# A change to a kernel

A Trainium2 kernel in raw Bass. Each change is traced through the code before it is run; then its result is given, and at the end why.

## The inputs

From the reference program:

~~~python
kernel_name = 'mk_vit_tower_d1_tok_img768_r4_6ebbcb'
~~~

The reference program's inputs, by name, type and shape:

~~~text
x: float32 [32, 3, 96, 96]
L0_tok_W: float32 [192, 768]
L0_tok_b: float32 [192]
L0_attn_w_norm1: float32 [192]
L0_attn_W_in: float32 [384, 192]
L0_attn_W_gate: float32 [384, 192]
L0_attn_W_xproj: float32 [128, 384]
L0_attn_W_dt: float32 [384, 96]
L0_attn_b_dt: float32 [384]
L0_attn_A_log: float32 [384, 16]
L0_attn_D_skip: float32 [384]
L0_attn_W_out: float32 [192, 384]
L0_attn_w_ffn_norm: float32 [192]
L0_attn_W_up: float32 [512, 192]
L0_attn_W_gate_ffn: float32 [512, 192]
L0_attn_W_down: float32 [192, 512]
L0_ffn_scale: float32 [192]
L0_ffn_gate_w: float32 [16, 192]
L0_ffn_gate_b: float32 [16]
L0_ffn_w1: float32 [16, 192, 384]
L0_ffn_b1: float32 [16, 384]
L0_ffn_w2: float32 [16, 192, 192]
L0_ffn_b2: float32 [16, 192]
~~~

## The kernel

This version passes the check below. Parts that the changes do not touch are left out, as marked.

~~~python
from contextlib import ExitStack
import numpy as np
import concourse.bass as bass
import concourse.mybir as mybir
F32 = mybir.dt.float32
F32R = mybir.dt.float32r
ALU = mybir.AluOpType
ACT = mybir.ActivationFunctionType
AX = mybir.AxisListType
P = 128
IMAGES, TOKENS_PER_IMAGE = 32, 36
CHUNK_IMAGES = 8
CHUNKS = IMAGES // CHUNK_IMAGES
T = CHUNK_IMAGES * TOKENS_PER_IMAGE
PATCH_DIM, HIDDEN, INNER, STATES, DT_RANK, FFN_DIM = 768, 192, 384, 16, 96, 512
REST = HIDDEN - P
EXPERTS, TOP_K, EXPERT_DIM = 16, 4, 192
KP = PATCH_DIM // P
NJ = INNER // P
# ... lines 20 to 23 left out
UNITS = 3 * PAIRS
PAIR_COLS = 6 * P
LIMIT, ALPHA = 7.0, 1.702
PAD_LOGIT = -3.0e38
MIX_ROWS = 32 + EXPERTS
DOWNS = 3 * (UNITS // 2)
CUTS = (4, 7, 7, 7, 7)
NC = len(CUTS)
TOKENS = tuple(n * TOKENS_PER_IMAGE for n in CUTS)
BEGIN = tuple(sum(TOKENS[:c]) for c in range(NC))
TM = max(TOKENS)
HM = TM // 2
ROW_TILES = 2
STEPS_PER_BLOCK = STATES // 2
SCAN_STEPS = NJ * STEPS_PER_BLOCK
C_PAIRS = STATES // 2
FILL_SLOTS, A_SLOTS, STATE_SLOTS, READ_SLOTS = 2, 3, 3, 3
HID_TILES = 8
ROUTE_SLOTS = 4
FACTOR_SLOTS = 2
EMBED_PARTS = KP // 2
# ... lines 45 to 51 left out
        self.sem, self.per_cut, self.unit = semaphore, per_cut, unit
    def at(self, cut, k):
        return (cut * self.per_cut + k) * self.unit
def stored_pieces(c):
    out, at, end = [], BEGIN[c], BEGIN[c] + TOKENS[c]
# ... lines 57 to 66 left out
def before_scan():
    turns = [[("embed", k)] for k in range(EMBED_PARTS)]
    turns[-1] += [("embedded", 0)]
    turns += [[("mean", 0)], [("center", 0), ("square", 0)], [("variance", 0)], [("roots", 0), ("power", 0)],
              [("diagonal", 0)], [("spread", 0)], [("scale", 0)]]
    for j in range(NJ):
        turns += [[("inproj", j), ("gate", j)], [("z", j)]]
    turns += [[("xproj", 0), ("dt_in", 0)], [("bc_copy", 0), ("bc_high", 0)],
              [("bc_low", 0), ("delta", 0), ("delta_abs", 0)], [("delta_max", 0)], [("delta", 1), ("delta_abs", 1)],
              [("delta_max", 1), ("delta_exp", 0), ("factor", 0)]]
    for k in range(FACTORS):
        turns.append([("poly", k)] + ([("factor", k + 1)] if k + 1 < FACTORS else []))
    return turns + [[("log1p", 0), ("drive", 0)]]
def c_turns():
    return [[("c_spread", p), ("c_copy", p)] for p in range(C_PAIRS)]
def after_scan():
    turns = [[("outproj", 0)], [("outproj", 1)], [("y1_add", 0), ("square2", 0)], [("variance2", 0)],
             [("roots2", 0), ("power2", 0)], [("diagonal2", 0)], [("spread2", 0)], [("scale2", 0)]]
    for k in range(NF):
        turns += [[("ffn_up", k), ("ffn_tanh", k)], [("ffn_product", k)]]
    return turns + [[("down", 0)], [("down", 1)], [("h1", 0)], [("mean3", 0)], [("center3", 0), ("square3", 0)],
                    [("variance3", 0)], [("roots3", 0), ("power3", 0)], [("diagonal3", 0)], [("spread3", 0)],
                    [("scale3", 0), ("t_high", 0)], [("t_low", 0)]]
def expert_turns():
    unit_turns = []
    for un in range(UNITS):
        first, second = [("x_gate", un)], [("x_linear", un), ("x_min", un), ("x_tanh", un)]
        if un:
            first += [("x_copy", un - 1), ("x_act", un - 1), ("x_clip", un - 1), ("x_glu", un - 1)]
            second += [("x_scale", un - 1)]
        unit_turns += [first, second]
    last = UNITS - 1
    unit_turns += [[("x_copy", last), ("x_act", last), ("x_clip", last), ("x_glu", last)], [("x_scale", last)]]
    turns = [[("x_logits", 0)], [("x_topk", 0)], [("x_exp", 0)] + unit_turns[0],
             [("x_route", 0), ("x_min", 0), ("x_tanh", 0)], [("x_turn", 0)], [("x_mix", 0)],
             [("x_linear", 0)], [("x_start", 0)]] + unit_turns[2:]
    out, downs, ready = [], 0, []
    for n, turn in enumerate(turns):
        out.append(list(turn))
        for step, un in turn:
            if step == "x_scale" and un % 2:
                ready += [(n + 2, 3 * (un // 2) + k) for k in range(3)]
        room = 2 if len(ready) > 3 else 1
        while ready and room and ready[0][0] <= n:
            out[-1].append(("x_down", ready.pop(0)[1]))
            downs += 1
            room -= 1
    while ready:
        out.append([("x_down", ready.pop(0)[1])])
        downs += 1
    assert downs == DOWNS
    return out + [[("x_finish", 0)]]
def of_cut(c, turns):
    return [[(c, *step) for step in turn] for turn in turns]
# ... lines 121 to 156 stand in the diff
            elif c + 1 < NC:
                out += [(c + 1, "decay", 0), (c + 1, "fill", 0)]
            out.append((c, "drive_b", i))
            j, r = divmod(i - 2, STEPS_PER_BLOCK)
            if i > 2 and r == 0:
                out.append((c, "y", j - 1))
            if i == 2 and c:
                out.append((c - 1, "y", NJ - 1))
                after += of_cut(c - 1, after_scan())
# ... lines 166 to 177 stand in the diff
            elif c:
                out.append((c - 1, "collect", SCAN_STEPS - 2 + i))
    last = NC - 1
    out += [(last, "collect", SCAN_STEPS - 2), (last, "collect", SCAN_STEPS - 1), (last, "y", NJ - 1)]
# ... lines 182 to 193 stand in the diff
              identity, out_main, out_rest):
    ORDER = schedule()
    with ExitStack() as ctx:
        def sb(name, shape, dt=F32):
            return ctx.enter_context(nc.sbuf_tensor(name, shape, dt))
# ... lines 199 to 202 left out
        w_embed = sb("w_embed", [P, KP, 2 * P])
        w_in = sb("w_in", [P, 2, INNER])
        w_in_rest = sb("w_in_rest", [P, 2, INNER])
        w_xproj = sb("w_xproj", [P, NJ, P])
        w_dt = sb("w_dt", [DT_RANK, INNER])
# ... lines 208 to 226 left out
        at, first = {}, 0
        for name, n in (("embed_b", 2), ("norm1", 2), ("norm2", 2), ("norm3", 2), ("dt_b", NJ),
# ... lines 229 to 231 left out
        def col(name, k):
            return vec[:, at[name] + k:at[name] + k + 1]
        h0s = sb("h0s", [P, 3, 2, TM])
        y1s = sb("y1s", [P, 3, 2, TM])
        zs = sb("zs", [P, 2, NJ, TM])
        dts = sb("dts", [P, 2, NJ, TM])
        us = sb("us", [P, 2, NJ, TM])
        bc_parts = sb("bc_parts", [P, 2, TM], F32R)
        c_all = sb("c_all", [P, STATES, TM])
        x_patch = sb("x_patch", [P, KP, TM])
        centered = sb("centered", [P, 2, TM])
        squares = sb("squares", [P, 2, TM])
        normed = squares
        roots_1 = sb("roots_1", [HM, 2, 2 * ROW_TILES])
        diag_1 = sb("diag_1", [HM, 2 * ROW_TILES, HM])
        dt_in = sb("dt_in", [DT_RANK, TM])
# ... lines 248 to 254 stand in the diff
        decay_rows = read[0:NJ * GROUPS_PER_BLOCK, 0, 0:P]
        y = sb("y", [P, NJ, TM])
        squares2 = sb("squares2", [P, 2, TM])
# ... lines 258 to 260 left out
        ffn = sb("ffn", [P, NF, TM])
        ffn_tanhs = sb("ffn_tanhs", [P, TM])
        ffn_gate = sb("ffn_gate", [P, TM])
        centered3 = ffn[:, 0:2, :]
        t_in = sb("t_in", [P, 2, TM])
        t_high = sb("t_high", [P, 2, TM], F32R)
        t_low = sb("t_low", [P, 2, TM], F32R)
        base = sb("base", [P, 2, TM])
# ... lines 269 to 275 left out
        mix_w = sb("mix_w", [P, TM])
        mix_half = sb("mix_half", [EXPERTS, TM])
        route_rows = sb("route_rows", [P, ROUTE_SLOTS, TM])
        hid = sb("hid", [P, HID_TILES, TM])
        result = sb("result", [P, 2 * TM])
        HALF = PAIR_COLS // 2
        w1 = sb("w1", [P, 2, 3, PAIR_COLS], F32R)
        scratch = sb("scratch", [P, max(9 * TM, 3 * 2 * HALF)])
        w1_raw = scratch[:, 0:3 * 2 * HALF].rearrange("p (b a n) -> p b a n", b=3, a=2)
        def piece(n):
            return scratch[:, n * TM:(n + 1) * TM]
# ... lines 287 to 290 left out
        pre = bank("pre")[:, 0, :]
        post = bank("post")[:, 0, :]
# ... lines 293 to 295 left out
        mix_rows = [nc.dram_tensor(f"mix_rows{k}", [EXPERTS, TM], F32).ap() for k in range(2)]
# ... lines 297 to 308 left out
        decay_exp = signal("decay_exp", 0)
# ... lines 310 to 314 left out
        patches_in = signal("patches_in", 0)
        pe_embed = signal("pe_embed", 1)
        embedded = signal("embedded", 2)
        pe_mean = signal("pe_mean", 1)
        is_centered = signal("is_centered", 1)
        squared = signal("squared", 1)
        pe_var = signal("pe_var", 1)
        root_raised = signal("root_raised", 1)
        root_taken = signal("root_taken", 1)
        root_spread = signal("root_spread", 1)
        pe_root = signal("pe_root", 1)
        norm_ready = signal("norm_ready", 2)
        pe_in = signal("pe_in", NJ)
        tanh_ready = signal("tanh_ready", NJ)
        z_ready = signal("z_ready", NJ)
        pe_xproj = signal("pe_xproj", 1)
        dt_in_ready = signal("dt_in_ready", 1)
        bc_copied = signal("bc_copied", 1)
# ... lines 333 to 342 left out
        c_ready = signal("c_ready", C_PAIRS)
# ... lines 344 to 395 left out
        def run(steps):
            for c, step, i in ORDER:
                if step in steps:
                    steps[step](c, i)
        raw_decay = result[:, 2 * P:2 * P + NJ * GROUPS_PER_BLOCK]
        raw_state = result[0:64, 0:2 * P].rearrange("p (k n) -> p k n", k=2)
        def tok(c):
# ... lines 403 to 408 stand in the diff
            return tile[:, i % tile.shape[1], 0:2 * tok(c)]
        def by_state(ap):
            return ap.rearrange("p (k t) -> p k t", k=2)
        def over_images(ap):
            return ap.rearrange("p (n l) -> p n l", l=TOKENS_PER_IMAGE)[:, :, 1:TOKENS_PER_IMAGE]
        def states_of(i):
            j, r = divmod(i, STEPS_PER_BLOCK)
            return j, 2 * r
        def twice(ap):
            return ap.unsqueeze(1).to_broadcast([P, 2, ap.shape[1]])
        EMBED_LOADS = ((vec[:, :], vectors), (mean_ones[:, :], ones_mean),
                       (ident[:, :], identity), (raw_decay, decay_log))
        SSM_LOADS = ((w_in[:, :, :], in_w), (w_in_rest[0:REST, :, :], in_w_rest),
                     (w_xproj[:, :, :], xproj_w), (raw_state, state_pick),
                     (w_dt[:, :], dt_w))
# ... lines 424 to 429 left out
        def _(sp):
            def patch_rows(c):
                return [(slice(a, a + n), patches[(chunk - 1) % CHUNKS][:, :, f:f + n])
                        for a, chunk, f, n in stored_pieces(c)]
            def load_raw(n):
                e, part = divmod(n, 2)
                sp.dma_start(w1_raw[:, n % 3, :, :], expert_w1[e][:, :, part * HALF:(part + 1) * HALF])\
                    .then_inc(w1_raw_in[n % 3].sem, 16)
            def split_w1(_, n):
                if n >= 3:
                    sp.wait_ge(w1_low_done.sem, 2 * (n - 2))
                if n >= 4 and n % 2 == 0:
                    e = n // 2 - 2
                    sp.dma_start(w1_store[e], w1[:, e % 2, :, :].bitcast(F32)).then_inc(w1_stored[e % 2].sem, 16)
                if n >= 3:
                    load_raw(n)
                if n == 2 * PAIRS - 1:
                    for e in (PAIRS - 2, PAIRS - 1):
                        sp.wait_ge(w1_low_done.sem, 2 * (2 * e + 2))
                        sp.dma_start(w1_store[e], w1[:, e % 2, :, :].bitcast(F32))\
                            .then_inc(w1_stored[e % 2].sem, 16)
                    for k in range(2):
                        sp.wait_ge(w1_stored[k].sem, 16 * PAIRS // 2)
# ... lines 453 to 459 stand in the diff
            def load_route(c, un):
                pair_, k = divmod(un, 3)
                slot = un % ROUTE_SLOTS
                for part in range(2):
                    e = 2 * pair_ + (k if k < 2 else part)
                    sp.dma_start(route_rows[part * REST:(part + 1) * REST, slot, 0:tok(c)],
                                 mix_rows[c % 2][e:e + 1, 0:tok(c)].to_broadcast([REST, tok(c)]))\
                        .then_inc(route_in[slot].sem, 16)
            def x_linear(c, un):
                e = un // 3
                if un % 3 == 2 and (e + 2 < PAIRS or c + 1 < NC):
                    sp.wait_ge(pe_linear.sem, pe_linear.at(c, un + 1))
                    sp.dma_start(w1[:, e % 2, :, :].bitcast(F32), w1_store[(e + 2) % PAIRS])\
                        .then_inc(w1_in[e % 2].sem, 16)
            def x_start(c, _):
                sp.wait_ge(mix_halved.sem, mix_halved.at(c, 1))
                sp.dma_start(mix_rows[c % 2][:, 0:tok(c)], mix_half[:, 0:tok(c)]).then_inc(mix_kept.sem, 16)
                sp.wait_ge(mix_kept.sem, mix_kept.at(c, 1))
                for un in range(ROUTE_SLOTS):
                    load_route(c, un)
            def x_scale(c, un):
                if un + ROUTE_SLOTS < UNITS:
                    sp.wait_ge(hid_ready.sem, hid_ready.at(c, un + 1))
                    load_route(c, un + ROUTE_SLOTS)
            def x_finish(c, _):
                sp.wait_ge(result_part.sem, result_part.at(c, 1))
                for a, chunk, f, n in stored_pieces(c):
                    sp.dma_start(out_main[chunk][:, f:f + n], result[:, a:a + n]).then_inc(stored.sem, 16)
                sp.wait_ge(result_part.sem, result_part.at(c, 3))
                for a, chunk, f, n in stored_pieces(c):
                    sp.dma_start(out_rest[chunk][:, f:f + n], result[0:REST, TM + a:TM + a + n])\
                        .then_inc(stored.sem, 16)
            ((cols, rows),) = patch_rows(0)
            for n in range(EMBED_PARTS):
                k = slice(2 * n, 2 * n + 2)
                sp.dma_start(w_embed[:, k, :], embed_w[:, k, :]).then_inc(first_tiles[n].sem, 16)
                sp.dma_start(x_patch[:, k, cols], rows[:, k, :]).then_inc(first_tiles[n].sem, 16)
            for dst, src in EMBED_LOADS:
# ... lines 498 to 503 stand in the diff
            for j in range(NJ):
                sp.dma_start(decay[:, j, :], decay_rows[P // D8 * j:P // D8 * (j + 1), :]
                             .rearrange("a (b n) -> a b n", n=STATES)).then_inc(load_decay.sem, 16)
            sp.wait_ge(constants.sem, 1)
            for dst, src in LATE_LOADS:
                sp.dma_start(dst, src).then_inc(load_late.sem, 16)
            run({"split_w1": split_w1, "embedded": embedded_, "x_start": x_start, "x_scale": x_scale,
                 "x_linear": x_linear, "x_finish": x_finish})
            sp.wait_ge(patches_in.sem, 16 * loads_until(NC - 1))
            sp.wait_ge(stored.sem, 16 * stores_until(NC - 1))
        @block.tensor
        def _(pe):
            def mm(out, lhsT, rhs, start, stop, shared=False):
                return nc.tensor.matmul(out, lhsT, rhs, start=start, stop=stop, skip_group_check=shared)
# ... lines 518 to 529 stand in the diff
            def feature_mean(out, x, c, done):
                mm(out, mean_ones[:, :], x[:, 0, 0:tok(c)], True, False)
                mm(out, mean_rest[:, :], x[:, 1, 0:tok(c)], False, True).then_inc(done.sem, 1)
            def mean(c, _):
                if not c:
# ... lines 535 to 541 stand in the diff
            def token_means(bank_, x, c, done):
                h = tok(c) // 2
                for i in range(ROW_TILES):
                    o = bank_[0:h, i:i + 1]
                    mm(o, x[:, 0, h * i:h * (i + 1)], mean_ones[:, 0:1], True, False)
                    last = mm(o, x[:, 1, h * i:h * (i + 1)], mean_rest[:, 0:1], False, True)
                last.then_inc(done.sem, 1)
            def spread_roots(bank_, diag, n, c, done):
                h = tok(c) // 2
                out = bank_[:, 0:n * ROW_TILES * h].rearrange("p (k t) -> p k t", t=h)
# ... lines 552 to 561 stand in the diff
            def inproj(c, j):
                if j == 0:
                    if not c:
                        pe.wait_ge(load_ssm.sem, 16 * len(SSM_LOADS))
                        pe.wait_ge(in_halved.sem, 1)
# ... lines 567 to 578 stand in the diff
                    pe.wait_ge(dt_in_ready.sem, dt_in_ready.at(c, 1))
                    pe.wait_ge(bc_copied.sem, bc_copied.at(c, 1))
# ... lines 581 to 587 stand in the diff
                return mm(out, lhsT, bc_parts[:, c % 2, 0:tok(c)], True, True)
            def c_spread(c, p):
                if not c and p == 0:
                    pe.wait_ge(picks_rounded.sem, 1)
                if p == 0:
                    pe.wait_ge(bc_low_done.sem, bc_low_done.at(c, 1))
                    pe.wait_ge(v_max.sem, v_max.at(c, NJ))
# ... lines 595 to 601 stand in the diff
                    pe.wait_ge(bc_low_done.sem, bc_low_done.at(c, 1))
                if i >= FILL_SLOTS:
                    pe.wait_ge(scanned.sem, scanned.at(c, i - FILL_SLOTS + 1))
                elif c:
                    pe.wait_ge(scanned.sem, scanned.at(c - 1, SCAN_STEPS - FILL_SLOTS + i + 1))
                for k in range(2):
                    last = pick(half(fills[:, i % FILL_SLOTS, :], c, k), 0, 2 * i % STATES + k, c)
                last.then_inc(pe_b.sem, 1)
            def collect(c, i):
                j, r = divmod(i, STEPS_PER_BLOCK)
# ... lines 612 to 614 left out
                for k in range(2):
                    last = mm(half(y_sum, c, 0), ident[:, :], half(read[:, i % READ_SLOTS, :], c, k),
                              r == 0 and k == 0, r == STEPS_PER_BLOCK - 1 and k == 1)
                last.then_inc(pe_y.sem, 1)
            def outproj(c, m):
# ... lines 620 to 625 stand in the diff
                for j in range(NJ):
                    last = mm(half(post, c, m), w_out[:, j, m * P:(m + 1) * P], y[:, j, 0:tok(c)],
                              j == 0, j == NJ - 1)
                if m:
                    last.then_inc(pe_out.sem, 1)
            def variance2(c, _):
                pe.wait_ge(squared2.sem, squared2.at(c, 1))
                token_means(post, squares2, c, pe_var2)
            def spread2(c, _):
                pe.wait_ge(root_spread2.sem, root_spread2.at(c, 1))
                spread_roots(post, diag_2, 1, c, pe_root2)
            def ffn_up(c, k):
# ... lines 638 to 641 left out
                two_tiles(half(post, c, 0), w_ffn, w_ffn_rest, 0, k, normed2, c)
                two_tiles(half(post, c, 1), w_ffn, w_ffn_rest, 1, k, normed2, c).then_inc(pe_ffn.sem, 1)
            def down(c, m):
                if m == 0:
                    pe.wait_ge(ffn_ready.sem, ffn_ready.at(c, NF))
                for k in range(NF):
                    last = mm(half(post, c, m), w_down[:, k, m * P:(m + 1) * P], ffn[:, k, 0:tok(c)],
                              k == 0, k == NF - 1)
                if m:
                    last.then_inc(pe_down.sem, 1)
            def mean3(c, _):
                pe.wait_ge(h1_ready.sem, h1_ready.at(c, 1))
                feature_mean(half(post, c, 0), h0s[:, c % 3], c, pe_mean3)
            def variance3(c, _):
                pe.wait_ge(squared2.sem, squared2.at(c, 2))
                token_means(post, squares2, c, pe_var2)
            def spread3(c, _):
                pe.wait_ge(root_spread2.sem, root_spread2.at(c, 2))
                spread_roots(post, diag_2, 2, c, pe_root2)
            def x_logits(c, _):
# ... lines 662 to 667 left out
                for i in range(ROW_TILES):
                    o = gate_up[0:h, EXPERTS * i:EXPERTS * (i + 1)]
                    mm(o, t_in[:, 0, h * i:h * (i + 1)], w_router[:, :], True, False)
                    last = mm(o, t_in[:, 1, h * i:h * (i + 1)], w_router_rest[:, :], False, True)
                last.then_inc(pe_logits.sem, 1)
            def x_turn(c, _):
# ... lines 674 to 677 left out
                for i in range(ROW_TILES):
                    last = nc.tensor.transpose(linear_up[0:EXPERTS, h * i:h * (i + 1)], route[0:h, i, :],
                                               ident[0:h, 0:h])
                last.then_inc(pe_mix.sem, 1)
# ... lines 682 to 689 left out
            def experts_up(bank_, e, first, c):
                cols = slice(first, first + P)
# ... lines 692 to 696 left out
                mm(o, w[:, 0, :], low[:, 0, :], False, False)
                mm(o, w[:, 2, :], high[:, 1, :], False, False)
                return mm(o, w[:, 2, :], low[:, 1, :], False, True)
# ... lines 700 to 717 left out
            def x_down(c, n):
# ... lines 719 to 723 left out
                if part < 2:
                    un = first + part
                    mm(half(sums, c, 0), w2[:, un, 0:P], hid[:, un % HID_TILES, 0:tok(c)], False,
                       un == UNITS - 1, True)
                else:
                    for k in range(2):
                        last = mm(half(sums, c, 1)[k * REST:(k + 1) * REST, :], w2[:, first + k, P:HIDDEN],
                                  hid[:, (first + k) % HID_TILES, 0:tok(c)], False, last_pair, True)
                    last.then_inc(pe_hid.sem, 1)
            run({"embed": embed, "mean": mean, "variance": variance, "spread": spread, "inproj": inproj,
                 "xproj": xproj, "delta": delta, "c_spread": c_spread, "fill": fill, "collect": collect,
# ... lines 735 to 738 left out
        def _(act):
            def activate(out, in_, func, **kw):
                return nc.scalar.activation(out, in_, func, **kw)
            def embedded_(c, _):
                if c >= 3:
# ... lines 744 to 750 stand in the diff
                activate(squares[:, :, 0:tok(c)], centered[:, :, 0:tok(c)], ACT.Square).then_inc(squared.sem, 1)
                if not c:
                    act.wait_ge(decay_turned.sem, 1)
# ... lines 754 to 763 stand in the diff
                act.wait_ge(bc_copied.sem, bc_copied.at(c, 1))
                activate(bc_parts[0:32, c % 2, 0:tok(c)], bc[:, 0:tok(c)], ACT.Copy).then_inc(bc_high_done.sem, 1)
# ... lines 766 to 772 stand in the diff
                e = sp_exp[:, :, 0:tok(c)]
                activate(e, e, ACT.Exp, scale=-1.0).then_inc(exp_ready.sem, 1)
            def factor(c, k):
# ... lines 776 to 779 left out
                activate(factors[:, k % FACTOR_SLOTS, :, 0:tok(c)], sp_exp[:, :, 0:tok(c)], ACT.Square,
                         bias=shifts[:, k:k + 1]).then_inc(factor_ready.sem, 1)
            def c_copy(c, p):
# ... lines 783 to 789 stand in the diff
                        act.wait_ge(decay_ready.sem, 1)
                    act.wait_ge(poly_done.sem, poly_done.at(c, POLY_STEPS))
                if i >= A_SLOTS:
# ... lines 793 to 796 left out
                for k in range(2):
                    last = activate(over_images(half(a_bar[:, i % A_SLOTS, :], c, k)),
                                    over_images(dts[:, c % 2, j, 0:tok(c)]), ACT.Exp,
                                    scale=decay[:, j, n + k:n + k + 1])
                last.then_inc(decayed.sem, 1)
            def split_w1(_, n):
                e, part = divmod(n, 2)
                cols = slice(part * HALF, (part + 1) * HALF)
# ... lines 805 to 807 left out
                activate(w1[:, e % 2, 0, cols], w1_raw[:, n % 3, 0, :], ACT.Copy)
                activate(w1[:, e % 2, 2, cols], w1_raw[:, n % 3, 1, :], ACT.Copy).then_inc(w1_high_done.sem, 1)
            def square2(c, _):
                act.wait_ge(y1_added.sem, y1_added.at(c, 1))
                activate(squares2[:, :, 0:tok(c)], y1s[:, c % 3, :, 0:tok(c)], ACT.Square).then_inc(squared2.sem, 1)
            def ffn_tanh(c, k):
                act.wait_ge(pe_ffn.sem, pe_ffn.at(c, k + 1))
                activate(ffn_tanhs[:, 0:tok(c)], half(post, c, 0), ACT.Tanh, scale=0.5).then_inc(tanh_ready2.sem, 1)
            def square3(c, _):
                act.wait_ge(is_centered3.sem, is_centered3.at(c, 1))
                activate(squares2[:, :, 0:tok(c)], centered3[:, :, 0:tok(c)], ACT.Square).then_inc(squared2.sem, 1)
            def t_high_copy(c, _):
# ... lines 820 to 822 left out
                activate(t_high[:, :, 0:tok(c)], t_in[:, :, 0:tok(c)], ACT.Copy).then_inc(t_high_ready.sem, 1)
            def x_exp(c, _):
                act.wait_ge(route_steps.sem, route_steps.at(c, 6))
                r = route[0:tok(c) // 2, :, :]
                activate(r, r, ACT.Exp).then_inc(route_exp.sem, 1)
            def x_mix(c, _):
                act.wait_ge(pe_mix.sem, pe_mix.at(c, 1))
                activate(mix_w[0:EXPERTS, 0:tok(c)], half(linear_up, c, 0)[0:EXPERTS], ACT.Copy)\
# ... lines 831 to 834 left out
                activate(mix_half[:, 0:tok(c)], mix_w[0:EXPERTS, 0:tok(c)], ACT.Copy, scale=0.5)\
                    .then_inc(mix_halved.sem, 1)
            def x_copy(c, un):
# ... lines 838 to 840 left out
                activate(l_raw[un % 2][:, 0:tok(c)], half(linear_up, c, 0), ACT.Identity, bias=col("b1_linear", un))\
                    .then_inc(linear_copied.sem, 1)
            def x_tanh(c, un):
# ... lines 844 to 846 left out
                activate(g_tanh[:, 0:tok(c)], g_min[un % 2][:, 0:tok(c)], ACT.Tanh, scale=ALPHA / 2)\
# ... lines 848 to 850 left out
            run({"embedded": embedded_, "square": square, "gate": gate, "dt_in": dt_in_copy, "bc_high": bc_high,
                 "delta_abs": delta_abs, "delta_exp": delta_exp, "factor": factor, "c_copy": c_copy,
                 "decay": decay_step, "split_w1": split_w1, "square2": square2, "ffn_tanh": ffn_tanh,
                 "square3": square3, "t_high": t_high_copy, "x_exp": x_exp, "x_mix": x_mix, "x_copy": x_copy,
                 "x_tanh": x_tanh})
        @block.vector
# ... lines 857 to 863 stand in the diff
                v = bank_[0:h, 0:ROW_TILES]
                dve.tensor_scalar(root[0:h, 0, 0:ROW_TILES], v, ln_eps, None, ALU.add)
                dve.tensor_scalar(root[0:h, 0, ROW_TILES:], v, 1.0 + rms_eps, ln_eps * rms_eps, ALU.mult, ALU.add)\
                    .then_inc(done.sem, 1)
            def make_diagonal(root, diag, n, c, done):
                h, n = tok(c) // 2, n * ROW_TILES
                dve.tensor_tensor(diag[0:h, 0:n, 0:h], ident[0:h, 0:h].unsqueeze(1).to_broadcast([h, n, h]),
                                  root[0:h, 1, 0:n].unsqueeze(2).to_broadcast([h, n, h]), ALU.mult)\
# ... lines 872 to 878 stand in the diff
            def scale(c, _):
# ... lines 880 to 896 stand in the diff
                                  bc_parts[0:32, c % 2, 0:tok(c)].bitcast(F32), ALU.subtract)\
                    .then_inc(bc_low_done.sem, 1)
            def delta_max(c, part):
# ... lines 900 to 906 stand in the diff
                dve.wait_ge(factor_ready.sem, factor_ready.at(c, k + 1))
                if k:
                    dve.wait_ge(poly_done.sem, poly_done.at(c, k))
                dve.scalar_tensor_tensor(dt, factors[:, k % FACTOR_SLOTS, :, 0:tok(c)], LOG1P[k][1],
                                         dt if k else sp_exp[:, :, 0:tok(c)], ALU.add, ALU.mult)\
                    .then_inc(poly_done.sem, 1)
            def log1p(c, _):
# ... lines 914 to 916 left out
                dve.scalar_tensor_tensor(dt, dt, LOG1P_SCALE, us[:, c % 2, :, 0:tok(c)], ALU.mult, ALU.add)\
                    .then_inc(poly_done.sem, 1)
            def drive(c, _):
                if not c:
                    dve.wait_ge(poly_done.sem, poly_done.at(c, POLY_STEPS))
                    dve.tensor_tensor(us[:, c % 2, :, 0:tok(c)], dts[:, c % 2, :, 0:tok(c)], zs[:, c % 2, :, 0:tok(c)],
                                      ALU.mult).then_inc(u_ready.sem, 1)
            def drive_b(c, i):
# ... lines 925 to 929 left out
                dve.tensor_tensor(b_x, twice(us[:, c % 2, j, 0:tok(c)]), b_x, ALU.mult).then_inc(bx_ready.sem, 1)
            def advance(c, i):
# ... lines 932 to 937 left out
                dve.tensor_tensor_scan(pair(state, i, c), pair(a_bar, i, c), pair(fills, i, c), 0.0,
                                       ALU.mult, ALU.add).then_inc(scanned.sem, 1)
            def y_block(c, j):
                dve.wait_ge(pe_y.sem, pe_y.at(c, STEPS_PER_BLOCK * (j + 1)))
                dve.scalar_tensor_tensor(y[:, j, 0:tok(c)], zs[:, c % 2, j, 0:tok(c)], col("skip", j),
                                         half(y_sum, c, 0), ALU.mult, ALU.add).then_inc(y_ready.sem, 1)
            def y1_add(c, _):
                dve.wait_ge(pe_out.sem, pe_out.at(c, 1))
                y1 = y1s[:, c % 3, :, 0:tok(c)]
                dve.tensor_tensor(y1, y1, both(post, c), ALU.add).then_inc(y1_added.sem, 1)
            def roots2(c, _):
                dve.wait_ge(pe_var2.sem, pe_var2.at(c, 1))
                raise_roots(roots_2, post, 1e-6, 0.0, c, root_raised2)
# ... lines 951 to 953 left out
            def scale2(c, _):
                dve.wait_ge(pe_root2.sem, pe_root2.at(c, 1))
                for m in range(2):
                    dve.scalar_tensor_tensor(normed2[:, m, 0:tok(c)], y1s[:, c % 3, m, 0:tok(c)], col("norm2", m),
                                             half(post, c, 0), ALU.mult, ALU.mult).then_inc(norm_ready2.sem, 1)
            def ffn_product(c, k):
                dve.wait_ge(tanh_ready2.sem, tanh_ready2.at(c, k + 1))
                dve.scalar_tensor_tensor(ffn_gate[:, 0:tok(c)], ffn_tanhs[:, 0:tok(c)], 1.0, half(post, c, 0),
                                         ALU.add, ALU.mult).then_inc(ffn_gated.sem, 1)
                dve.wait_ge(ffn_gated.sem, ffn_gated.at(c, k + 1))
                dve.scalar_tensor_tensor(ffn[:, k, 0:tok(c)], ffn_gate[:, 0:tok(c)], 0.5, half(post, c, 1),
                                         ALU.mult, ALU.mult).then_inc(ffn_ready.sem, 1)
            def h1(c, _):
                dve.wait_ge(pe_down.sem, pe_down.at(c, 1))
                y1, h0 = y1s[:, c % 3, :, 0:tok(c)], h0s[:, c % 3, :, 0:tok(c)]
                dve.tensor_tensor(y1, y1, both(post, c), ALU.add).then_inc(y2_added.sem, 1)
# ... lines 970 to 981 left out
            def scale3(c, _):
                dve.wait_ge(pe_root2.sem, pe_root2.at(c, 2))
                for m in range(2):
                    dve.scalar_tensor_tensor(t_in[:, m, 0:tok(c)], centered3[:, m, 0:tok(c)], col("norm3", m),
                                             half(post, c, 1), ALU.mult, ALU.mult).then_inc(t_ready.sem, 1)
# ... lines 987 to 992 left out
            def x_topk(c, _):
# ... lines 994 to 1003 left out
                for i in range(ROW_TILES):
                    last = dve.max(top8[0:h, i, :], logits[0:h, i, 0:E])
                last.then_inc(route_steps.sem, 1)
# ... lines 1007 to 1010 left out
                for i in range(ROW_TILES):
                    last = dve.match_replace(replaced[0:h, i, :], top4[0:h, i, :], logits[0:h, i, :], -PAD_LOGIT)
                last.then_inc(route_steps.sem, 1)
# ... lines 1014 to 1018 left out
            def x_route(c, _):
# ... lines 1020 to 1023 left out
                dve.tensor_tensor(r, r, chosen[0:h, :, :], ALU.mult).then_inc(route_steps.sem, 1)
# ... lines 1025 to 1043 left out
            def x_act(c, un):
# ... lines 1045 to 1047 left out
                dve.scalar_tensor_tensor(g_act[:, 0:tok(c)], g_tanh[:, 0:tok(c)], 1.0, g_min[un % 2][:, 0:tok(c)],
                                         ALU.add, ALU.mult).then_inc(gate_act.sem, 1)
# ... lines 1050 to 1078 left out
        def _(pool):
# ... lines 1080 to 1083 left out
            def power(c, _):
                pool.wait_ge(root_raised.sem, root_raised.at(c, 1))
# ... lines 1086 to 1092 left out
            def scale(c, _):
# ... lines 1094 to 1099 left out
            def split_w1(_, n):
                e, part = divmod(n, 2)
                cols = slice(part * HALF, (part + 1) * HALF)
                pool.wait_ge(w1_high_done.sem, n + 1)
                pool.tensor_tensor(w1[:, e % 2, 1, cols], w1_raw[:, n % 3, 0, :],
                                   w1[:, e % 2, 0, cols].bitcast(F32), ALU.subtract).then_inc(w1_low_done.sem, 1)
# ... lines 1106 to 1110 left out
            def drive(c, _):
                if c:
                    pool.wait_ge(poly_done.sem, poly_done.at(c, POLY_STEPS))
                    pool.tensor_tensor(us[:, c % 2, :, 0:tok(c)], dts[:, c % 2, :, 0:tok(c)],
                                       zs[:, c % 2, :, 0:tok(c)], ALU.mult).then_inc(u_ready.sem, 1)
            def read_states(c, i):
                _, n = states_of(i)
                if i < STEPS_PER_BLOCK:
                    pool.wait_ge(c_ready.sem, c_ready.at(c, i + 1))
# ... lines 1120 to 1124 left out
                pool.tensor_tensor(by_state(pair(read, i, c)), by_state(pair(state, i, c)),
                                   c_all[:, n:n + 2, 0:tok(c)], ALU.mult).then_inc(read_out.sem, 1)
# ... lines 1127 to 1131 left out
            def scale3(c, _):
                pool.wait_ge(base_scaled.sem, base_scaled.at(c, 1))
                b = base[:, :, 0:tok(c)]
                pool.tensor_tensor(b, b, h0s[:, c % 3, :, 0:tok(c)], ALU.add).then_inc(base_ready.sem, 1)
# ... lines 1136 to 1142 left out
            def x_scale(c, un):
# ... lines 1144 to 1148 left out
                pool.tensor_tensor(hid[:, un % HID_TILES, 0:tok(c)], glu[:, 0:tok(c)], route_rows[:, slot, 0:tok(c)],
                                   ALU.mult).then_inc(hid_ready.sem, 1)
# ... lines 1151 to 1172 left out
def _picks():
# ... lines 1174 to 1177 left out
    col = np.arange(P)
    for part in range(2):
        for un in range(UNITS):
            pair, k = divmod(un, 3)
            expert = 2 * pair + (k if k < 2 else col // REST)
# ... lines 1183 to 1190 left out
def _layout(i):
# ... lines 1192 to 1195 left out
    w_in = np.stack([i["L0_attn_W_in"].T, i["L0_attn_W_gate"].T], axis=1)
# ... lines 1197 to 1242 left out
~~~

## The check

Each version is built for the chip and then run in the instruction-level simulator with its race detector on. The run must end, and the outputs must be finite and agree with the reference within bounds. A version can fail by a data race, a semaphore race, a deadlock, NaN or inf, wrong values, a read of memory that it has not written, or a refusal by the build. The simulator fills memory that was never written with NaN and refuses most reads of bytes that still belong to an earlier tile.

## Change 1, to the kernel above

~~~diff
--- before.py
+++ after.py
@@ -121,36 +121,43 @@
 def schedule():
     out = []
     splits = [(0, "split_w1", n) for n in range(2 * PAIRS)]
-    before, after, experts = [], [], []
-    owed = 0.0
-    def expert(n):
-        for _ in range(min(n, len(experts))):
-            out.extend(experts.pop(0))
+    before, spread, after, experts = [], [], [], []
+    owed = {"before": 0.0, "after": 0.0, "experts": 0.0}
+    def take(turns):
+        if turns:
+            out.extend(turns.pop(0))
+    def due(stream, rate):
+        owed[stream] += rate
+        n = int(owed[stream] + 1e-9)
+        owed[stream] -= n
+        return n
     def follow():
-        if not after:
-            return
-        c, step, _ = after[0][0]
-        if step == "scale3":
-            expert(len(experts))
-        out.extend(after.pop(0))
-        if step == "t_low":
-            experts.extend(of_cut(c, expert_turns()))
-    def prepare(c, i):
-        if before:
-            cut, step, k = before[0][0]
-            if step != "c_spread" or cut == c or i > 2 * STEPS_PER_BLOCK + k:
-                out.extend(before.pop(0))
+        if after:
+            c, step, _ = after[0][0]
+            if step == "scale3":
+                while experts:
+                    take(experts)
+            take(after)
+            if step == "t_low":
+                experts.extend(of_cut(c, expert_turns()))
+    before += of_cut(1, before_scan())
     for n, turn in enumerate(of_cut(0, before_scan())):
         if n in HEAD_SPLITS:
             out.append(splits.pop(0))
         out.extend(turn)
-    before += of_cut(0, c_turns())
+        if n >= SECOND_LAG:
+            take(before)
+    spread += of_cut(0, c_turns())
     for _ in range(HEAD_PAIRS):
-        out.extend(before.pop(0))
+        take(spread)
     out += [(0, "decay", 0), (0, "fill", 0)]
     for c in range(NC):
+        if c and c + 1 < NC:
+            before += of_cut(c + 1, before_scan())
         if c + 1 < NC:
-            before += of_cut(c + 1, before_scan() + c_turns())
+            spread += of_cut(c + 1, c_turns())
+        rate_before = 1.0 if not c else BEFORE_RATE
+        rate_after = AFTER_RATE if c + 1 < NC else 1.0
         for i in range(SCAN_STEPS):
             if i + 1 < SCAN_STEPS:
                 out += [(c, "decay", i + 1), (c, "fill", i + 1)]
@@ -166,12 +173,18 @@
             for half in range(2):
                 if half:
                     out += [(c, "advance", i), (c, "read", i)]
-                owed += TURNS_PER_HALF if experts else 0
-                expert(int(owed))
-                owed -= int(owed)
-                follow()
-                prepare(c, i)
-                if splits and half and (c or i % 3 == 0):
+                if experts:
+                    for _ in range(due("experts", EXPERT_RATE)):
+                        take(experts)
+                if after:
+                    for _ in range(due("after", rate_after)):
+                        follow()
+                if before:
+                    for _ in range(due("before", rate_before)):
+                        take(before)
+                if spread and (spread[0][0][0] == c or not before and i > 2 * STEPS_PER_BLOCK + spread[0][0][2]):
+                    take(spread)
+                if splits and half and i % SPLIT_STEPS[min(c, 1)] == 0:
                     out.append(splits.pop(0))
             if i >= 2:
                 out.append((c, "collect", i - 2))
@@ -182,12 +195,16 @@
     after += of_cut(last, after_scan())
     while after or experts:
         follow()
-        expert(1)
-    assert not before and not splits
+        take(experts)
+    assert not before and not splits and not spread
     return out
 HEAD_SPLITS = (10, 13, 16, 18)
 HEAD_PAIRS = 3
-TURNS_PER_HALF = 1.3
+SECOND_LAG = 11
+SPLIT_STEPS = (6, 1)
+BEFORE_RATE = 0.85
+AFTER_RATE = 0.7
+EXPERT_RATE = 1.4
 def vit_tower(nc, patches, embed_w, in_w, in_w_rest, xproj_w, dt_w, out_w, ffn_w, ffn_w_rest,
               ffn_down, router_w, router_w_rest, router_b, expert_w1, expert_w2, expert_b2,
               vectors, decay_log, unit_pick, group_pick, state_pick, channel_sum, ones_mean,
@@ -248,7 +265,7 @@
         bc = sb("bc", [32, TM])
         sp_exp = sb("sp_exp", [P, NJ, TM])
         factors = sb("factors", [P, FACTOR_SLOTS, NJ, TM])
-        gate_tanh = factors[:, 0, 0, :]
+        gate_tanh = sb("gate_tanh", [P, TM])
         a_bar = sb("a_bar", [P, A_SLOTS, 2 * TM])
         state = sb("state", [P, STATE_SLOTS, 2 * TM])
         read = sb("read", [P, READ_SLOTS, 2 * TM])
@@ -403,6 +420,10 @@
             return TOKENS[c]
         def half(bank_, c, k):
             return bank_[:, k * tok(c):(k + 1) * tok(c)]
+        def pre_of(c):
+            return post if c == 1 else pre
+        def patches_of(c):
+            return hid[:, 0:KP, :] if c == 1 else x_patch
         def both(bank_, c):
             return bank_[:, 0:2 * tok(c)].rearrange("p (k t) -> p k t", k=2)
         def pair(tile, i, c):
@@ -453,7 +474,7 @@
                     for k in range(2):
                         sp.dma_start(w1[:, k, :, :].bitcast(F32), w1_store[k]).then_inc(w1_in[k].sem, 16)
             def embedded_(c, _):
-                if c + 1 < NC:
+                if c and c + 1 < NC:
                     sp.wait_ge(pe_embed.sem, pe_embed.at(c, 1))
                     for cols, rows in patch_rows(c + 1):
                         sp.dma_start(x_patch[:, :, cols], rows).then_inc(patches_in.sem, 16)
@@ -498,6 +519,8 @@
                 sp.dma_start(dst, src).then_inc(load_embed.sem, 16)
             for dst, src in SSM_LOADS:
                 sp.dma_start(dst, src).then_inc(load_ssm.sem, 16)
+            for cols, rows in patch_rows(1):
+                sp.dma_start(patches_of(1)[:, :, cols], rows).then_inc(patches_in.sem, 16)
             for n in range(3):
                 load_raw(n)
             sp.wait_ge(decay_exp.sem, 1)
@@ -518,12 +541,15 @@
             def embed(c, part):
                 if c and part == 0:
                     pe.wait_ge(patches_in.sem, 16 * loads_until(c))
-                    pe.wait_ge(c_ready.sem, c_ready.at(c - 1, C_PAIRS))
+                    if c == 1:
+                        pe.wait_ge(decay_exp.sem, 1)
+                    else:
+                        pe.wait_ge(c_ready.sem, c_ready.at(c - 1 if c > 2 else 0, C_PAIRS))
                 if not c:
                     pe.wait_ge(first_tiles[part].sem, 2 * 16)
                 for k in (2 * part, 2 * part + 1):
                     for m in range(2):
-                        last = mm(half(pre, c, m), w_embed[:, k, m * P:(m + 1) * P], x_patch[:, k, 0:tok(c)],
+                        last = mm(half(pre_of(c), c, m), w_embed[:, k, m * P:(m + 1) * P], patches_of(c)[:, k, 0:tok(c)],
                                   k == 0 and m == 0, k == KP - 1, True)
                 if part == EMBED_PARTS - 1:
                     last.then_inc(pe_embed.sem, 1)
@@ -535,7 +561,7 @@
                     pe.wait_ge(rows_zeroed.sem, 1)
                     pe.wait_ge(load_embed.sem, 16 * len(EMBED_LOADS))
                 pe.wait_ge(embedded.sem, embedded.at(c, 2))
-                feature_mean(half(pre, c, 0), h0s[:, c % 3], c, pe_mean)
+                feature_mean(half(pre_of(c), c, 0), h0s[:, c % 3], c, pe_mean)
                 if not c:
                     nc.tensor.transpose(post[0:NJ * GROUPS_PER_BLOCK, 0:P], raw_decay, ident[:, :])\
                         .then_inc(decay_turned.sem, 1)
@@ -552,10 +578,10 @@
                 mm(out, ones[0:h, :], diag[0:h, 0:n * ROW_TILES, 0:h], True, True).then_inc(done.sem, 1)
             def variance(c, _):
                 pe.wait_ge(squared.sem, squared.at(c, 1))
-                token_means(pre, squares, c, pe_var)
+                token_means(pre_of(c), squares, c, pe_var)
             def spread(c, _):
                 pe.wait_ge(root_spread.sem, root_spread.at(c, 1))
-                spread_roots(pre, diag_1, 2, c, pe_root)
+                spread_roots(pre_of(c), diag_1, 2, c, pe_root)
             def two_tiles(out, w, w_rest, which, m, x, c):
                 mm(out, w[:, which, m * P:(m + 1) * P], x[:, 0, 0:tok(c)], True, False)
                 return mm(out, w_rest[:, which, m * P:(m + 1) * P], x[:, 1, 0:tok(c)], False, True)
@@ -567,12 +593,12 @@
                     pe.wait_ge(norm_ready.sem, norm_ready.at(c, 2))
                 else:
                     pe.wait_ge(z_ready.sem, z_ready.at(c, j))
-                two_tiles(half(pre, c, 1), w_in, w_in_rest, 1, j, normed, c)
-                two_tiles(half(pre, c, 0), w_in, w_in_rest, 0, j, normed, c).then_inc(pe_in.sem, 1)
+                two_tiles(half(pre_of(c), c, 1), w_in, w_in_rest, 1, j, normed, c)
+                two_tiles(half(pre_of(c), c, 0), w_in, w_in_rest, 0, j, normed, c).then_inc(pe_in.sem, 1)
             def xproj(c, _):
                 pe.wait_ge(z_ready.sem, z_ready.at(c, NJ))
                 for j in range(NJ):
-                    last = mm(half(pre, c, 0), w_xproj[:, j, :], zs[:, c % 2, j, 0:tok(c)], j == 0, j == NJ - 1)
+                    last = mm(half(pre_of(c), c, 0), w_xproj[:, j, :], zs[:, c % 2, j, 0:tok(c)], j == 0, j == NJ - 1)
                 last.then_inc(pe_xproj.sem, 1)
             def delta(c, part):
                 if part == 0:
@@ -581,7 +607,7 @@
                 else:
                     pe.wait_ge(v_max.sem, v_max.at(c, 2))
                 for j in ((0, 1) if part == 0 else (2,)):
-                    last = mm(half(pre, c, j % 2), w_dt[:, j * P:(j + 1) * P], dt_in[:, 0:tok(c)], True, True)
+                    last = mm(half(pre_of(c), c, j % 2), w_dt[:, j * P:(j + 1) * P], dt_in[:, 0:tok(c)], True, True)
                 last.then_inc(pe_dt.sem, 1)
             def pick(out, which, n, c):
                 lhsT = pick_state[:, which, n:n + 1].to_broadcast([P, P])
@@ -595,7 +621,7 @@
                 else:
                     pe.wait_ge(c_ready.sem, c_ready.at(c, p))
                 for k in range(2):
-                    last = pick(half(pre, c, k), 1, 2 * p + k, c)
+                    last = pick(half(pre_of(c), c, k), 1, 2 * p + k, c)
                 last.then_inc(pe_c.sem, 1)
             def fill(c, i):
                 if i == 0:
@@ -620,6 +646,7 @@
                 if m == 0:
                     if not c:
                         pe.wait_ge(load_late.sem, 16 * len(LATE_LOADS))
+                        pe.wait_ge(c_ready.sem, c_ready.at(1, C_PAIRS))
                     else:
                         pe.wait_ge(base_scaled.sem, base_scaled.at(c - 1, 1))
                     pe.wait_ge(y_ready.sem, y_ready.at(c, NJ))
@@ -744,7 +771,7 @@
                     act.wait_ge(base_ready.sem, base_ready.at(c - 3, 1))
                 act.wait_ge(pe_embed.sem, pe_embed.at(c, 1))
                 for m in range(2):
-                    activate(h0s[:, c % 3, m, 0:tok(c)], half(pre, c, m), ACT.Identity, bias=col("embed_b", m))\
+                    activate(h0s[:, c % 3, m, 0:tok(c)], half(pre_of(c), c, m), ACT.Identity, bias=col("embed_b", m))\
                         .then_inc(embedded.sem, 1)
             def square(c, _):
                 act.wait_ge(is_centered.sem, is_centered.at(c, 1))
@@ -754,10 +781,10 @@
                     activate(decay_rows[:, :], post[0:NJ * GROUPS_PER_BLOCK, 0:P], ACT.Exp).then_inc(decay_exp.sem, 1)
             def gate(c, j):
                 act.wait_ge(pe_in.sem, pe_in.at(c, j + 1))
-                activate(gate_tanh[:, 0:tok(c)], half(pre, c, 1), ACT.Tanh, scale=0.5).then_inc(tanh_ready.sem, 1)
+                activate(gate_tanh[:, 0:tok(c)], half(pre_of(c), c, 1), ACT.Tanh, scale=0.5).then_inc(tanh_ready.sem, 1)
             def dt_in_copy(c, _):
                 act.wait_ge(pe_xproj.sem, pe_xproj.at(c, 1))
-                activate(dt_in[:, 0:tok(c)], half(pre, c, 0)[0:DT_RANK], ACT.Copy).then_inc(dt_in_ready.sem, 1)
+                activate(dt_in[:, 0:tok(c)], half(pre_of(c), c, 0)[0:DT_RANK], ACT.Copy).then_inc(dt_in_ready.sem, 1)
             def bc_high(c, _):
                 if not c:
                     act.wait_ge(constants.sem, 1)
@@ -766,7 +793,7 @@
             def delta_abs(c, part):
                 act.wait_ge(pe_dt.sem, pe_dt.at(c, part + 1))
                 for j in ((0, 1) if part == 0 else (2,)):
-                    activate(sp_exp[:, j, 0:tok(c)], half(pre, c, j % 2), ACT.Abs, bias=col("dt_b", j))\
+                    activate(sp_exp[:, j, 0:tok(c)], half(pre_of(c), c, j % 2), ACT.Abs, bias=col("dt_b", j))\
                         .then_inc(v_abs.sem, 1)
             def delta_exp(c, _):
                 act.wait_ge(v_abs.sem, v_abs.at(c, NJ))
@@ -783,7 +810,7 @@
                 if c:
                     act.wait_ge(read_out.sem, read_out.at(c - 1, SCAN_STEPS - STEPS_PER_BLOCK + p + 1))
                 act.wait_ge(pe_c.sem, pe_c.at(c, p + 1))
-                activate(c_all[:, 2 * p:2 * p + 2, 0:tok(c)], both(pre, c), ACT.Copy).then_inc(c_ready.sem, 1)
+                activate(c_all[:, 2 * p:2 * p + 2, 0:tok(c)], both(pre_of(c), c), ACT.Copy).then_inc(c_ready.sem, 1)
             def decay_step(c, i):
                 if i == 0:
                     if not c:
@@ -857,7 +884,7 @@
         def _(dve):
             def center(c, _):
                 dve.wait_ge(pe_mean.sem, pe_mean.at(c, 1))
-                dve.tensor_tensor(centered[:, :, 0:tok(c)], h0s[:, c % 3, :, 0:tok(c)], twice(half(pre, c, 0)),
+                dve.tensor_tensor(centered[:, :, 0:tok(c)], h0s[:, c % 3, :, 0:tok(c)], twice(half(pre_of(c), c, 0)),
                                   ALU.subtract).then_inc(is_centered.sem, 1)
             def raise_roots(root, bank_, ln_eps, rms_eps, c, done):
                 h = tok(c) // 2
@@ -872,7 +899,7 @@
                     .then_inc(done.sem, 1)
             def roots(c, _):
                 dve.wait_ge(pe_var.sem, pe_var.at(c, 1))
-                raise_roots(roots_1, pre, 1e-5, 1e-6, c, root_raised)
+                raise_roots(roots_1, pre_of(c), 1e-5, 1e-6, c, root_raised)
             def diagonal(c, _):
                 dve.wait_ge(root_taken.sem, root_taken.at(c, 1))
                 make_diagonal(roots_1, diag_1, 2, c, root_spread)
@@ -880,17 +907,17 @@
                 dve.wait_ge(pe_root.sem, pe_root.at(c, 1))
                 for m in range(2):
                     dve.scalar_tensor_tensor(normed[:, m, 0:tok(c)], centered[:, m, 0:tok(c)], col("norm1", m),
-                                             half(pre, c, 1), ALU.mult, ALU.mult).then_inc(norm_ready.sem, 1)
+                                             half(pre_of(c), c, 1), ALU.mult, ALU.mult).then_inc(norm_ready.sem, 1)
                     if m == 0:
                         dve.tensor_tensor(y1s[:, c % 3, :, 0:tok(c)], centered[:, :, 0:tok(c)],
-                                          twice(half(pre, c, 0)), ALU.mult)
+                                          twice(half(pre_of(c), c, 0)), ALU.mult)
             def z_product(c, j):
                 dve.wait_ge(tanh_ready.sem, tanh_ready.at(c, j + 1))
-                dve.scalar_tensor_tensor(zs[:, c % 2, j, 0:tok(c)], gate_tanh[:, 0:tok(c)], 1.0, half(pre, c, 0),
+                dve.scalar_tensor_tensor(zs[:, c % 2, j, 0:tok(c)], gate_tanh[:, 0:tok(c)], 1.0, half(pre_of(c), c, 0),
                                          ALU.add, ALU.mult).then_inc(z_ready.sem, 1)
             def bc_copy(c, _):
                 dve.wait_ge(pe_xproj.sem, pe_xproj.at(c, 1))
-                dve.tensor_copy(bc[:, 0:tok(c)], half(pre, c, 0)[DT_RANK:P]).then_inc(bc_copied.sem, 1)
+                dve.tensor_copy(bc[:, 0:tok(c)], half(pre_of(c), c, 0)[DT_RANK:P]).then_inc(bc_copied.sem, 1)
             def bc_low(c, _):
                 dve.wait_ge(bc_high_done.sem, bc_high_done.at(c, 1))
                 dve.tensor_tensor(bc_parts[32:64, c % 2, 0:tok(c)], bc[:, 0:tok(c)],
@@ -900,7 +927,7 @@
                 js = (0, 1) if part == 0 else (2,)
                 dve.wait_ge(v_abs.sem, v_abs.at(c, js[-1] + 1))
                 for j in js:
-                    dve.tensor_scalar(us[:, c % 2, j, 0:tok(c)], half(pre, c, j % 2), col("dt_b", j), 0.0,
+                    dve.tensor_scalar(us[:, c % 2, j, 0:tok(c)], half(pre_of(c), c, j % 2), col("dt_b", j), 0.0,
                                       ALU.add, ALU.max).then_inc(v_max.sem, 1)
             def poly(c, k):
                 dt = dts[:, c % 2, :, 0:tok(c)]
~~~

### Trace

1. Hunks in order.
- `schedule()`: four streams (`before`, `spread`, `after`, `experts`). Cut 1's `before_scan()` starts inside cut 0's from turn 11. Rates are 0.85, 0.7 and 1.4; splits move.
- Constants: `SECOND_LAG`, `SPLIT_STEPS` and the rates.
- `gate_tanh` gets its own [128, TM] tile.
- `pre_of(c)` gives bank `post` for cut 1; `patches_of(c)` gives `hid[:, 0:KP, :]` for cut 1.
- SP: cut 1's patches load up front; `embedded_` loads only for c >= 1.
- PE `embed`: waits `decay_exp` for c = 1, `c_ready` of cut 0 for c = 2, and of c-1 from c = 3.
- `outproj(0)` waits `c_ready.at(1, C_PAIRS)`.
- Every stage-one user of `pre` on PE, ACT and DVE becomes `pre_of(c)`.

2. Sizes. TM = 7*36 = 252, so two halves of `post` take 504 fp32, within one 512-column bank. `hid` has 8 tiles and KP = 6, both F32, so the new operands have the shape and dtype of `x_patch`. `gate_tanh` adds 1008 bytes per partition; the total cannot be formed.

3. Patch loads. Cut 1 covers tokens 144 to 396, two pieces across the 288 boundary, both issued before SP's `decay_exp` wait. `embed(1, 0)` waits `16 * loads_until(1)`. `embedded_(1)` loads cut 2 only after `pe_embed.at(1, 1)`, so no later load can fill cut 1's count, and `x_patch` has been read by cut 0. `hid` is later written by `x_scale`, long after PE has passed `embed(1)`; the expert data reach Pool through later PE results.

4. Can cut 1's embed overwrite the turned decay in `post`? PE transposes it in `mean(0)` (turn 3), and ACT reads it with `.then_inc(decay_exp.sem, 1)`. `embed(1, 0)` waits `decay_exp` >= 1. The ACT read is covered.

5. Turn indices: embed 0-2, mean 3, center/square 4, variance 5, roots 6, diagonal 7, spread 8, scale 9, inproj/z 10-15, xproj 16, bc_copy 17, bc_low/delta 18, delta_max 19, delta 20, exp 21, poly from 22, log1p last. The count is N = 23 + FACTORS. Cut 1's turn m follows cut 0's turn m + 11, as long as cut 0 has one.

6. `squares` is also `normed`. Cut 0's last `inproj` is turn 14, and `mean(1)` is placed right after it. PE matmuls complete in order, so `pe_mean` for cut 1 proves the `normed` reads done. `center(1)` waits on that and `square(1)` waits on `is_centered`. `centered` was last read on DVE at turn 9, and by ACT before `embedded_(1)`. This lag is enough.

7. `roots_1` and `diag_1`: their cut 0 readers precede `mean(1)` or are ordered through `root_taken`. `gate_tanh`: `gate(1, 0)` waits `pe_in`, behind `norm_ready(1, 2)`, which DVE raises after z(0, 2). Its old alias in `factors` would have met cut 0's polynomial; the new tile removes that. `dt_in`: `pe_xproj(1)` is behind `delta(0, 1)` on PE. `bc`: `bc_copy(1)` waits `pe_xproj(1)`, which PE issues behind `delta(0, 1)`'s wait on `v_max`, raised by DVE after `bc_low(0)`, which waited `bc_high_done`.

8. `sp_exp`: `delta_abs(1, 0)` is cut 1's turn 18, placed after n = 29 or, if cut 0 has fewer turns, behind all of them. The last `factor(0, k)` sits at n = 20 + FACTORS, so eight factors or fewer keep ACT's issue order; up to seven, ACT also knows these reads complete, through the `factor_ready` wait of `poly(0, k)`, `bc_copied(1)` and `pe_dt(1)`. DVE's read in `poly(0, 0)` precedes `bc_copied(1)`, which PE's `delta(1, 0)` waits for. `dts`, `us` and `zs` use c % 2.

9. Counts with `.at`: each step of cut 0 precedes the same step of cut 1. For `u_ready`, DVE adds cut 0's and Pool adds cut 1's after `poly_done` of cut 1, which DVE raises later than `drive(0)`. No mixing appears.

10. `post` handover. Cut 1's spreads: at c = 0, `i > 16 + p` with i at most 23 issues p = 0..6 at i = 17..23. p = 7 goes at c = 1, i = 0. `outproj(0)` enters at c = 1, i = 2 and waits all eight copies. PE order and wait agree.

11. The same leftover exists at the next cut: `c_spread(2, 7)` is left for c = 2, i = 0, half 0, but `before` is served first there. If `embed(3, 0)` were taken first, PE would wait `c_ready.at(2, 8)` ahead of the matmul that feeds it, a deadlock. The accumulator decides. At c = 0 the rate is 1.0, remainder 0. At c = 1, N turns take ceil(N / 0.85) halves. N = 26: 31 halves, remainder 0.35. N = 27: 32 halves, remainder 0.20; adding 0.85 gives 1.05, one turn taken, PE stuck. N = 28: 33 halves, remainder 0.05; then 0.90, no turn, and the spread goes first. At c = 3 for N = 28: 0.05 + 28.05 = 28.10, remainder 0.10, then 0.95, again safe. So FACTORS = 5 is safe while 3 or 4 hangs.

12. FACTORS is set in lines left out. Only a rough hint exists: 0.85 over the 34 halves before i = 17 gives 28.9, which fits N = 28 closely. That does not prove it. For cut 2, `embed(2, 0)` waits `c_ready.at(0, 8)`, issued during c = 0, and holds no risk.

13. Cut 2 against earlier cuts: z_product(2) writes `zs[0]` on DVE after y(0, 2), which is at c = 1, i = 2. `poly(2, 0)` waits `factor_ready`, behind ACT's decays of cut 0. `bc_parts[0]` was last read by cut 0's fills, earlier on PE than xproj(2). Ordered.

14. Splits: four in the head, i = 0, 6, 12, 18 at c = 0, then i = 0..7 at c = 1, making 16. At rate 0.7 the experts of cut 0 start much later than i = 7, and `x_gate` waits `w1_in`, which SP loads only after its last `w1_low_done` and `w1_stored` waits, so the raw area in `scratch` is free.

15. Weighing. Buffers, banks and counts close on printed lines. The riskiest new access is cut 1's square into `squares` while cut 0's `normed` is being read, closed by `mean(1)` following `inproj(0, 2)` on PE. The one open point is the remainder in step 11, a certain deadlock for some factor counts and none for five. The fit of the rate tips the forecast slightly to a pass, with deadlock the clear alternative.

Verdict before the run: it passes the check (chance of passing: 55 in 100).

### Result

The version deadlocked.

~~~text
DeadlockException: Deadlock detected!
simulate(): machine quiescent with 50 timeline(s) still parked — deadlock:
  core 0 I-1200: parked on SemWait { wait: SyncWait { sync_type: semaphore, id: 150, ant_name: Some("c_ready"), wait_mode: sem_ge_imm, wait_value: Some(24), wait_reg: None }, receive_overhead_ns: 29 }
  core 0 I-144: parked on SemWait { wait: SyncWait { sync_type: semaphore, id: 202, ant_name: Some("hid_ready"), wait_mode: sem_ge_imm, wait_value: Some(1), wait_reg: None }, receive_overhead_ns: 0 }
  core 0 I-4229: parked on SemWait { wait: SyncWait { sync_type: semaphore, id: 149, ant_name: Some("pe_c"), wait_mode: sem_ge_imm, wait_value: Some(24)
~~~

## Trying a fix

Step 11 found it. Eight copies per cut make I-1200's `c_ready` 24 equal `c_ready.at(2, 8)`, and I-4229's `pe_c` 24 the input of `c_copy(2, 7)`; the message is cut there. `spread` must be served before `before`, which also covers cut 3.

~~~diff
--- before.py
+++ after.py
@@ -180,9 +180,9 @@
                     for _ in range(due("after", rate_after)):
                         follow()
+                if spread and (spread[0][0][0] == c or not before and i > 2 * STEPS_PER_BLOCK + spread[0][0][2]):
+                    take(spread)
                 if before:
                     for _ in range(due("before", rate_before)):
                         take(before)
-                if spread and (spread[0][0][0] == c or not before and i > 2 * STEPS_PER_BLOCK + spread[0][0][2]):
-                    take(spread)
                 if splits and half and i % SPLIT_STEPS[min(c, 1)] == 0:
                     out.append(splits.pop(0))
~~~

The one leftover spread of each cut now enters at i = 0, half 0, ahead of any `embed` of the next cut, so `c_ready.at(c, C_PAIRS)` is fed by earlier work. The rates and all buffers stay. In cut 0 the swapped turns use different banks, `pre` and `post`, and separate counts. What remains is a race in the second half of the run, which the deadlock could have hidden; the ordering of `squares`, `zs` and `h0s` seems closed. Chance of passing: 77 in 100.

The patched version passed the check.

The pass bears out the stream order as the fault, and the patch cures it. The patched version was not run on a chip. The streams, rates and banks of the change all stay, so nothing of it is given up. "The one leftover spread of each cut" is false for cut 0: `HEAD_PAIRS = 3` leaves five pairs, and `embed(1, 0)` already enters in the head. That is harmless, since cut 1 uses `post`.

## Why change 1 failed

The rule comes from the code: PE's stream is issued in `ORDER`, so a matmul that feeds a wait must stand before that wait. The old kernel kept `before_scan() + c_turns()` in one list, which put every `c_spread` ahead of the next cut's embed. The Trainium skill's PSUM page says that MATMULs start and complete in program order, so a chip would hang too (not run).

The trace in hindsight. Steps 12 and 15 argued away what step 11 had found: "0.85 over the 34 halves before i = 17 gives 28.9, which fits N = 28 closely". A rate that finishes 28 turns in time also finishes any fewer, so this does not select FACTORS = 5.

Step 11 named only 3 and 4 as values that hang. With N = 23 + FACTORS, the remainders for FACTORS 1 to 9 are 0.65, 0.50, 0.35, 0.20, 0.05, 0.75, 0.60, 0.45 and 0.30. All but the one for 5 reach 1 after adding 0.85.

Step 8's issue order bounds FACTORS: the last factor turn is 20 + FACTORS and must not exceed 29. The step's limit of eight keeps ACT's issue order, but nine also keeps it, because cut 0's turn 29 is emitted before cut 1's turn 18. Six of the seven values from 1 to 7, for which ACT also knows its reads complete, therefore hang, and nothing printed in the failing version enforces the order, which should have made deadlock the forecast. The patched version no longer depends on the remainder. It serves one pair before the next cut's `embed`, so it needs that no more than one pair is left over, which holds for each of these nine counts.

To carry over. When one ordered work list is split into streams paced by rates, check each wait on an in-order engine whose producer sits in another stream. Where the order depends on an accumulated remainder, tabulate it for every admissible count, and do not assume the one value that happens to be safe.
